# A change to a kernel

A Trainium2 kernel in raw Bass. Each change is traced through the code before it is run; then its result is given, and at the end why.

## The inputs

From the reference program:

~~~python
kernel_name = 'mk_seq_postln_d1_jaxref_r4_21fde0'
_drawn_inputs = setup_inputs
def setup_inputs(seed: int=0):
    np.random.seed(seed)
    _w = jnp.asarray
    def _L0_attn_setup():
        import jax, jax.numpy as jnp
        import numpy as np
        D_MODEL = 512
        NUM_HEADS = 16
        HEAD_DIM = D_MODEL // NUM_HEADS
        def _rotary(x, head_dim):
            T = x.shape[-2]
            pos = jnp.arange(T, dtype=jnp.float32)[:, None]
            dim = jnp.arange(head_dim // 2, dtype=jnp.float32)[None, :]
            angle = pos * (1.0 / jnp.power(10000.0, 2.0 * dim / head_dim))
            cos = jnp.cos(angle)
            sin = jnp.sin(angle)
            x1 = x[..., :head_dim // 2]
            x2 = x[..., head_dim // 2:]
            return jnp.concatenate([x1 * cos - x2 * sin, x2 * cos + x1 * sin], axis=-1)
        key = jax.random.key(seed)
        ks = jax.random.split(key, 9)
        B, T, D, H, HD = (2, 512, D_MODEL, NUM_HEADS, HEAD_DIM)
        s = 1.0 / np.sqrt(D)
        return {'x': jax.random.normal(ks[0], (B, T, D), jnp.float32), 'Wq': jax.random.normal(ks[1], (D, D), jnp.float32) * s, 'bq': jnp.zeros((D,), jnp.float32), 'Wk': jax.random.normal(ks[2], (D, HD), jnp.float32) * s, 'bk': jnp.zeros((HD,), jnp.float32), 'Wv': jax.random.normal(ks[3], (D, HD), jnp.float32) * s, 'bv': jnp.zeros((HD,), jnp.float32), 'Wo': jax.random.normal(ks[4], (D, D), jnp.float32) * s, 'bo': jnp.zeros((D,), jnp.float32)}
    _L0_attn_in = _L0_attn_setup()
    def _L0_ffn_setup():
        import jax, jax.numpy as jnp
        import numpy as np
        EPS = 1e-08
        def _quantize(w):
            gamma = jnp.mean(jnp.abs(w))
            return jnp.clip(jnp.round(w / (gamma + EPS)), -1.0, 1.0)
        def _bitlinear(x, w):
            return jnp.matmul(x, _quantize(w).T)
        key = jax.random.key(seed)
        k1, k2, k3, k4 = jax.random.split(key, 4)
        d, h = (512, 1408)
        x = jax.random.normal(k1, (4, 512, d), dtype=jnp.float32)
        w1 = jax.random.normal(k2, (h, d), dtype=jnp.float32)
        w2 = jax.random.normal(k3, (h, d), dtype=jnp.float32)
        w3 = jax.random.normal(k4, (d, h), dtype=jnp.float32)
        return {'x': x, 'w1': w1, 'w2': w2, 'w3': w3}
    _L0_ffn_in = _L0_ffn_setup()
    _d = {'L0_attn_x': _L0_attn_in['x'], 'L0_attn_Wq': _L0_attn_in['Wq'], 'L0_attn_bq': _L0_attn_in['bq'], 'L0_attn_Wk': _L0_attn_in['Wk'], 'L0_attn_bk': _L0_attn_in['bk'], 'L0_attn_Wv': _L0_attn_in['Wv'], 'L0_attn_bv': _L0_attn_in['bv'], 'L0_attn_Wo': _L0_attn_in['Wo'], 'L0_attn_bo': _L0_attn_in['bo'], 'L0_ffn_w1': _L0_ffn_in['w1'], 'L0_ffn_w2': _L0_ffn_in['w2'], 'L0_ffn_w3': _L0_ffn_in['w3']}
    _x0 = _d['L0_attn_x']
    _d['L0_attn_x'] = jax.random.normal(jax.random.fold_in(jax.random.key(seed), 1), (4, 512, 512), dtype=_x0.dtype)
    del _x0
    return _d
def setup_inputs(seed=0):
    import zlib
    import numpy as np
    out = dict(_drawn_inputs(seed))
    spreads = {'L0_attn_bq': (0.0, 0.553),
     'L0_attn_bk': (0.0, 0.764),
     'L0_attn_bv': (0.0, 0.1),
     'L0_attn_bo': (0.0, 0.1)}
    factors = {}
    for name, (base, spread) in spreads.items():
        noise = np.random.default_rng([zlib.crc32(name.encode()), seed]).standard_normal(out[name].shape)
        drawn = base * np.exp(spread * noise) if base else spread * noise
        out[name] = jnp.asarray(drawn.astype(out[name].dtype))
    for name, factor in factors.items():
        out[name] = (out[name] * factor).astype(out[name].dtype)
    return out
~~~

## The kernel

This version passes the check below. Parts that the changes do not touch are left out, as marked.

~~~python
from contextlib import ExitStack
import numpy as np
import concourse.bass as bass
from concourse import mybir
F32 = mybir.dt.float32
F32R = mybir.dt.float32r
F16 = mybir.dt.float16
I32 = mybir.dt.int32
I8 = mybir.dt.int8
F8 = mybir.dt.float8e4
ALU = mybir.AluOpType
ACT = mybir.ActivationFunctionType
AX = mybir.AxisListType
P = 128
B, T, D, H, F = 4, 512, 512, 16, 1408
HD = D // H
DT = D // P
TT = T // P
HG = H * HD // P
HPG = H // HG
FT = F // P
PAIRS = TT // 2
SCALE = float(HD) ** -0.5
LN_EPS = 1e-5
Q_EPS = 1e-8
W_BYTE = 64.0
W_SCALE = 2.0
H_SCALE = 16.0
U_SCALE = W_SCALE * H_SCALE
G_SCALE = 2 * U_SCALE * W_SCALE
P_SCALE = 2.0 ** 12
V_TOP = 14
EXPONENT = 0x7F800000
PTR = 6
PSLOTS = 4
QR = 4
SUMS = 4
PIECES = 4
FIRST_RING = 4
WARM = 10
UNITS = ["q0", "k", "q1", "q2", "q3"]
FIRST_Q_AT = [3, 7, 11, 15]
FIRST_Q = [(0, 2), (0, 3), (1, 0), (1, 1)]
ABS_AT = [0, 0, 1, 1, 2, 3, 4, 5]
TOTAL_AT = [3, 7]
FIRST_POOL_ROTATES = ("q1", "q2", "q3")
ROUND = 1.5 * 2.0 ** 23
BESIDE = [
    [("vp", 0)],
    [("dn3", -2)],
    [("sums3", -1), ("ctx3", -1)],
    [("q2", 0), ("vs", 0)],
    [("wo0", -1), ("vb", 0)],
    [("wo1", -1)],
    [("q3", 0)],
    [("wo2", -1)],
    [("wo3", -1)],
    [("ht0", -1), ("ht1", -1)],
    [("q0", 1)],
    [("ht2", -1), ("ht3", -1)],
    [("ctx0", 0)],
    [("sums0", 0), ("up0", -1)],
    [("up1", -1)],
    [("up2", -1)],
    [("up3", -1)],
    [("up4", -1)],
    [("up5", -1)],
    [("up6", -1)],
    [("sums1", 0), ("ctx1", 0)],
    [("up7", -1)],
    [("up8", -1)],
    [("up9", -1)],
    [("up10", -1)],
    [("kp", 1)],
    [("dn0", -1)],
    [("ks", 1)],
    [("dn1", -1)],
    [("sums2", 0), ("ctx2", 0)],
    [("q1", 1)],
    [("dn2", -1)],
]
LAST_BESIDE = {10: [], 25: [("wa0", 0), ("sums2", 0)], 26: [("da0", -1)], 27: [("db0", -1)], 28: [("dc0", -1)],
               29: [("ctx2", 0)], 30: [("wa1", 0)], 31: [("wb0", 0), ("wb1", 0)]}
TAIL = ([("dn0", B - 2)] + [(f"wo{t}", B - 1) for t in range(TT)] + [("sums3", B - 1)]
        + [(f"dn{t}", B - 2) for t in range(1, TT)] + [(f"ht{t}", B - 1) for t in range(TT)]
        + [(f"up{f}", B - 1) for f in range(FT)] + [(f"dn{t}", B - 1) for t in range(TT)])
NORMS = [(s, ln, t) for s in range(B - 2) for ln in range(2) for t in range(TT)]
# ... lines 88 to 90 left out
def beside(b, k):
    uses = LAST_BESIDE.get(k, BESIDE[k]) if b == B - 1 else BESIDE[k]
    return [(use, b + of) for use, of in uses if not (use[:2] == "dn" and b + of < 0)
            and not (b == 1 and (use, of) in (("sums3", -1), ("ctx3", -1), ("vp", 0)))]
def up_at(b, k):
    for use, _ in beside(b, k) if k >= 0 else []:
        if use[:2] == "up":
            return int(use[2:])
    return None
def banks_of(use, s):
    kind, n = use[:2], int(use[-1]) if use[-1].isdigit() else 0
    if kind == "up":
        return ["a", "be"[int(use[2:]) % 2]]
# ... lines 104 to 111 left out
    if kind == "ht":
        return [("abeb" if s == B - 1 else "ebeb")[n]]
    if kind in ("kp", "ks", "vp", "vs", "vb"):
        return ["e"]
    if use == "k":
        return ["b"]
    if use[:4] == "sums":
        return ["a" if s == 0 else "s2" if use == "sums3" and s == B - 1 else "e"]
    if use[0] == "q":
        return ["e" if use == "q3" and s else "a"]
    return []
def fill_order():
    fills = {"a": [("q0", 0), ("q1", 0)], "b": [("k", 0)], "e": []}
    fills["a"] += [("q2", 0), ("sums0", 0), ("q3", 0), ("sums1", 0), ("q0", 1), ("sums2", 0), ("q1", 1),
                   ("sums3", 0)]
    fills["e"].append(("vp", 1))
# ... lines 128 to 137 left out
FILLS = fill_order()
def at(bank, use, s):
    return FILLS[bank].index((use, s)) + 1
def norm_count(s, ln, t):
    return NORMS.index((s, ln, t)) + 1
def pool_rotates(s, name):
    return s > 0 or name in FIRST_POOL_ROTATES
def unit_count(s, name):
    return s * len(UNITS) + UNITS.index(name)
def layer(nc, xT, x, wq, small, wo, b_rows, w1, w2, w3, table, out):
    with ExitStack() as ctx:
        def sb(name, shape, dt=F32):
            return ctx.enter_context(nc.sbuf_tensor(name, shape, dt))
        def sem(name):
            return ctx.enter_context(nc.semaphore(name))
# ... lines 153 to 156 left out
        q2 = sb("q2", [P, DT * F], I8)
        q3 = sb("q3", [P, FT * D], I8)
        b_sb = sb("b_sb", [P, HD + D])
        table_sb = sb("table_sb", [P, 2 * T + 2 * P])
# ... lines 161 to 213 left out
        q2v = q2[:, :].bitcast(F8).rearrange("p (k f) -> p k f", k=DT)
        q3v = q3[:, :].bitcast(F8).rearrange("p (f d) -> p f d", f=FT)
        def bank(name, n=1):
            return ctx.enter_context(nc.psum_tensor(name, [P, n * 512], F32))
# ... lines 218 to 234 left out
        abs_total = sem("abs_total")
        total_read = sem("total_read")
        thr_step = sem("thr_step")
        pool_step = sem("pool_step")
        rounded = sem("rounded")
# ... lines 240 to 250 left out
        kv_filled = sem("kv_filled")
        kv_drained = sem("kv_drained")
        cos_done = sem("cos_done")
        swapped = sem("swapped")
# ... lines 255 to 276 left out
        ctx_filled = sem("ctx_filled")
        ctx_done = sem("ctx_done")
        stat_done = sem("stat_done")
        mv_done = sem("mv_done")
# ... lines 281 to 295 left out
        def filled(use, s, n=0):
            name = banks_of(use, s)[n]
            return wide[name][1], at(name, use, s)
        def drained(use, s, n=0):
            name = banks_of(use, s)[n]
            return wide[name][2], at(name, use, s)
        def free(use, s, n=0):
            name = banks_of(use, s)[n]
            return wide[name][2], at(name, use, s) - 1
        def unit_filled(s, name):
            if (s, name) == (1, "k"):
                return kv_filled, 5
            return filled("ks" if name == "k" and s else name, s)
        def unit_drained(s, name):
            if (s, name) == (1, "k"):
                return kv_drained, 5
            return drained("ks" if name == "k" and s else name, s)
        def wide_bank(use, s, n=0):
            return wide[banks_of(use, s)[n]][0]
        def h_of(s):
            return h_last if s == B - 1 else h_sb
        def first_bank(n):
            return (score_banks[0:3] + [b_ps[:, :]])[n % FIRST_RING]
        def pair_banks(i):
            return s_ps[:, i % 2 * 1024:(i % 2 + 1) * 1024].rearrange("p (t k) -> p t k", t=2)
        def pair_of(b, h, i):
            return ((b - 1) * H + h) * PAIRS + i
        def q_slot(b, h):
            n = b * H + h
            if b == 0:
                return n % QR, q_in[n % QR], (n // QR + 1) * 16 * 4
            return n % QR, q_by_pool[n % QR], ((n - H) // QR + 1) * 16 * 4
        def stack(engine, b, h):
            n, name = b * H + h, f"q{h // HPG}"
            slot, stacked, _ = q_slot(b, h)
            if n >= QR:
                engine.wait_ge(scored, (n - QR + 1) * TT)
            engine.wait_ge(hi_done, unit_count(b, name) + 1)
            for r in (0, 2, 1, 3):
                half = (hi, lo)[r % 2]
                if r == 1:
                    engine.wait_ge(lo_done, unit_count(b, name) + 1)
                engine.dma_start(q_st[HD * r:HD * (r + 1), slot, :].bitcast(F32),
                                 half[HD * (h % HPG):HD * (h % HPG + 1), :].bitcast(F32)).then_inc(stacked, 16)
        def stacks_of_last(s, name):
            g = int(name[1:])
            heads = [(s, (g - 1) * HPG + j) if g else (s - 1, H - HPG + j) for j in range(HPG if s or g else 0)]
            return [q_slot(*head)[1:] for head in heads]
        def wide_reciprocals(g):
            return rc[:, g * HPG:(g + 1) * HPG, :].rearrange("p j t -> p t j").unsqueeze(3).broadcast_to(
                [P, TT, HPG, HD])
        def piece(ap, c, pieces=PIECES):
            return ap[:, c * DT * F // pieces:(c + 1) * DT * F // pieces]
        block = ctx.enter_context(nc.Block())
        @block.sync
        def _(sp):
            def load_xT(s):
                if s:
                    sp.wait_ge(*filled("q3", s - 1))
                for half in range(2):
                    cols = slice(half * DT * T // 2, (half + 1) * DT * T // 2)
                    sp.dma_start(xT_sb[:, :, :].rearrange("p k t -> p (k t)")[:, cols],
                                 xT[s, :, cols]).then_inc(xT_in[half], 16)
            def load_x(s):
                sp.dma_start(xb, x[s, :, :].rearrange("(t p) d -> p t d", p=P)).then_inc(x_in, 16)
            def store(s, t):
                if s < B - 1:
                    sp.wait_ge(normed, s * TT + t + 1)
                else:
                    sp.wait_ge(last_normed, t + 1)
                sp.dma_start(out[s, t * P:(t + 1) * P, :], h_of(s)[:, t, :]).then_inc(h_free[t], 16)
            def turn(b, h, i):
                n = pair_of(b, h, i) % PSLOTS
                sp.wait_ge(p_lo, pair_of(b, h, i) + 1)
                sp.wait_ge(ctx_filled, (b * H + h - PTR) // HPG + 1)
                sp.dma_start_transpose(
                    pt_half[:, (b * H + h) % PTR, i, :, :, :, :].rearrange("p s t k q -> p (s t k) q"),
                    p_half[n][:, :, :].rearrange("p s c -> p (s c)")).then_inc(turned[n], 16)
# ... lines 374 to 386 left out
            for h in range(3 * HPG, H):
                stack(sp, 0, h)
            sp.wait_ge(rounded, 2 * PIECES)
            load_x(0)
            sp.dma_start(stage[2], w3).then_inc(w_ffn[2], 16)
# ... lines 392 to 414 left out
        def _(pool):
# ... lines 416 to 418 left out
            def cosines(s, name):
                n = unit_count(s, name)
                pool.wait_ge(*unit_drained(s, name))
                pool.wait_ge(rotated, n)
                pool.tensor_tensor(rot[:, 0, :], raw[:, n % 2, :], cos_sb, ALU.mult).then_inc(cos_done, 1)
            def sines(s, name):
                n = unit_count(s, name)
                pool.wait_ge(swapped, n + 1)
                pool.tensor_tensor(rot[:, 1, :], rot[:, 1, :], sin_sb, ALU.mult).then_inc(sin_done, 1)
                pool.wait_ge(sin_done, n + 1)
                pool.wait_ge(cos_done, n + 1)
                pool.tensor_tensor(rot[:, 1, :], rot[:, 0, :], rot[:, 1, :], ALU.add).then_inc(rotated, 1)
            def rotation(s, name):
                cosines(s, name)
                if pool_rotates(s, name):
                    sines(s, name)
            def round_weight(n, c, place=None):
                w, q = piece(stage[n], c, PIECES), piece((q1, q2, q3)[n], c, PIECES)
                steps = 2 * (n * PIECES + (c if place is None else place))
                pool.tensor_scalar(w, w, thr[:, n, 0:1], ROUND, ALU.mult, ALU.add).then_inc(pool_step, 1)
                pool.wait_ge(pool_step, steps + 1)
                pool.tensor_scalar(w, w, ROUND + 1.0, ROUND - 1.0, ALU.min, ALU.max).then_inc(pool_step, 1)
                pool.wait_ge(pool_step, steps + 2)
                pool.tensor_scalar(q, w, -ROUND, W_BYTE, ALU.add, ALU.mult).then_inc(rounded, 1)
            def inverse_std(s, ln, t):
                n = norm_count(s, ln, t)
                pool.wait_ge(mv_done, n)
                pool.tensor_scalar(rstd[:, ln, t:t + 1], mv[:, ln, t, 1:2], LN_EPS, None,
                                   ALU.add).then_inc(eps_added, 1)
                pool.wait_ge(eps_added, n)
                pool.tensor_tensor(rstd[:, ln, t:t + 1], rstd[:, ln, t:t + 1], nhalf[:, :],
                                   ALU.pow).then_inc(rstd_done, 1)
                if ln == 0 or s < B - 1:
                    pool.wait_ge(rstd_done, n)
                    pool.tensor_scalar(shift[:, ln, t:t + 1], mv[:, ln, t, 0:1], rstd[:, ln, t:t + 1], -1.0, ALU.mult,
                                       ALU.mult).then_inc(shift_done, 1)
            def add_bias(s, t):
                pool.wait_ge(x_in, (s + 1) * 16)
                pool.tensor_tensor(xb[:, t, :], xb[:, t, :], bo_sb, ALU.add).then_inc(bo_added, 1)
            pool.wait_ge(table_in, 16)
            pool.wait_ge(b_in, 16)
            rotation(0, "q0")
            rotation(0, "k")
            pool.wait_ge(lo_done, unit_count(0, "k") + 1)
            rotation(0, "q1")
            rotation(0, "q2")
            pool.wait_ge(thr_step, 2)
            for c in range(PIECES):
                round_weight(0, c)
            rotation(0, "q3")
            pool.wait_ge(thr_step, 2 * 2)
            for c in range(PIECES):
                round_weight(1, c)
            rotation(1, "q0")
            cosines(1, "k")
            stack(pool, 1, 0)
            add_bias(0, 0)
            add_bias(0, 1)
            sines(1, "k")
            add_bias(0, 2)
            add_bias(0, 3)
            for h in range(1, HPG - 1):
                stack(pool, 1, h)
            for b in range(1, B):
                stack(pool, b, 3)
                if b > 1:
                    inverse_std(b - 2, 1, 2)
                rotation(b, "q1")
                if b > 1:
                    inverse_std(b - 2, 1, 3)
                stack(pool, b, 4)
                stack(pool, b, 5)
                rotation(b, "q2")
                stack(pool, b, 6)
                inverse_std(b - 1, 0, 0)
                inverse_std(b - 1, 0, 1)
                stack(pool, b, 7)
                inverse_std(b - 1, 0, 2)
                inverse_std(b - 1, 0, 3)
                if b == 1:
                    pool.wait_ge(thr_step, 2 * 3)
                    round_weight(2, 0, 0)
                    round_weight(2, 2, 1)
                stack(pool, b, 8)
                stack(pool, b, 9)
                rotation(b, "q3")
                if b == 1:
                    round_weight(2, 1, 2)
                    round_weight(2, 3, 3)
                add_bias(b, 0)
                stack(pool, b, 10)
                add_bias(b, 1)
                stack(pool, b, 11)
                add_bias(b, 2)
                add_bias(b, 3)
                for h in range(12, H):
                    stack(pool, b, h)
                if b < B - 1:
                    rotation(b + 1, "q0")
                if b < B - 1:
                    inverse_std(b - 1, 1, 0)
                    stack(pool, b + 1, 0)
                    stack(pool, b + 1, 1)
                    inverse_std(b - 1, 1, 1)
                    rotation(b + 1, "k")
                    stack(pool, b + 1, 2)
            for norm in NORMS[NORMS.index((B - 2, 1, 0)):]:
                inverse_std(*norm)
        @block.scalar
        def _(act):
            for half in range(2):
                rows = slice(half * DT // 2, (half + 1) * DT // 2)
                act.dma_start(wq_sb[:, rows, 0:P],
                              wq[half * D // 2:(half + 1) * D // 2, 0:P].rearrange("(k p) n -> p k n", p=P)).then_inc(
# ... lines 533 to 536 left out
            def unit(s, name):
                n = unit_count(s, name)
                act.wait_ge(cos_done, max(n - 1, 0))
                act.wait_ge(swapped, max(n - 1, 0))
                act.wait_ge(*unit_filled(s, name))
                if name == "k":
                    act.activation(raw[:, n % 2, :], (b_ps if s == 0 else c_ps if s == 1 else e_ps)[:, :], ACT.Identity,
                                   bias=bias[:, HG:HG + 1]).then_inc(unit_drained(s, name)[0], 1)
                else:
                    g = int(name[1:])
                    act.activation(raw[:, n % 2, :], wide_bank(name, s)[:, :], ACT.Identity, bias=bias[:, g:g + 1],
                                   scale=-SCALE).then_inc(unit_drained(s, name)[0], 1)
            def high_half(s, name):
                n = unit_count(s, name)
                act.wait_ge(rotated, n + 1)
                act.wait_ge(lo_done, n)
                for stacked, count in stacks_of_last(s, name):
                    act.wait_ge(stacked, count)
                act.activation(hi[:, :], rot[:, 1, :], ACT.Copy).then_inc(hi_done, 1)
            def key_copy(s):
                if s == 1:
                    act.wait_ge(kv_filled, 4)
                    act.activation(th[:, :], c_ps[:, :], ACT.Copy).then_inc(kv_drained, 1)
                    return
                act.wait_ge(gated, (s - 1) * FT)
                act.wait_ge(*filled("kp", s))
                act.activation(th[:, :], e_ps[:, :], ACT.Copy).then_inc(e_drained, 1)
            def value_copy(s):
                act.wait_ge(*filled("vp", s))
                act.activation(th[:, :], e_ps[:, :], ACT.Copy).then_inc(e_drained, 1)
            def h_rows(s, t):
                act.wait_ge(shift_done, norm_count(s, 0, t))
                if s < B - 1:
                    act.wait_ge(h_free[t], (s + 1) * 16)
                else:
                    act.wait_ge(turned[0], (B - 1) * H * PAIRS // PSLOTS * 16)
                    act.wait_ge(turned[1], (B - 1) * H * PAIRS // PSLOTS * 16)
                act.activation(h_of(s)[:, t, :], xb[:, t, :], ACT.Identity, bias=shift[:, 0, t:t + 1],
                               scale=rstd[:, 0, t:t + 1]).then_inc(h_ready, 1)
            def out_rows(s, t):
                act.wait_ge(shift_done, norm_count(s, 1, t))
                act.activation(h_of(s)[:, t, :], h_of(s)[:, t, :], ACT.Identity, bias=shift[:, 1, t:t + 1],
                               scale=rstd[:, 1, t:t + 1]).then_inc(normed, 1)
            def h_high(s, t):
                act.wait_ge(*filled(f"ht{t}", s))
                act.activation(hT[:, 0, :, t * P:(t + 1) * P],
                               wide_bank(f"ht{t}", s)[:, :].rearrange("p (k t) -> p k t", k=DT),
                               ACT.Copy, scale=H_SCALE).then_inc(h_hi, 1)
            def tanh(s, f):
                act.wait_ge(*filled(f"up{f}", s))
                act.wait_ge(gated, s * FT + f)
                act.activation(th[:, :], a_ps[:, :], ACT.Tanh, scale=0.5 / U_SCALE).then_inc(a_drained, 1)
            def g_high(s, f):
                act.wait_ge(gated, s * FT + f + 1)
                if f in (0, 5) and s == 0:
                    act.wait_ge(rounded, 2 * PIECES + (2 if f == 0 else PIECES))
                elif f == 0:
                    act.wait_ge(*filled("dn3", s - 1))
                act.activation(gT[:, 0, f, :], wide_bank(f"up{f}", s, 1)[:, :], ACT.Copy).then_inc(g_hi, 1)
            def first_exps(h, t):
                n = h * TT + t
                act.wait_ge(maxed, n + 1)
                if t == 0:
                    act.wait_ge(transposed, max(h - 1, 0) * TT)
                act.activation(p_sb[:, h % 2, t, :], first_bank(n), ACT.Exp,
                               bias=sh_sb[:, n % (2 * PSLOTS):n % (2 * PSLOTS) + 1], scale=-1.0,
                               accum_out=sums[:, h, t:t + 1]).then_inc(expd, 1)
            def exps(b, h, t):
                i = pair_of(b, h, t // 2)
                n = i % PSLOTS
                act.wait_ge(maxed, (b * H + h) * TT + (t // 2 + 1) * 2)
                if i >= PSLOTS:
                    act.wait_ge(turned[n], i // PSLOTS * 16)
                else:
                    act.wait_ge(transposed, (H if i else H - 1) * TT)
                act.activation(p_pair[n][:, t % 2, :], pair_banks(h * PAIRS + t // 2)[:, t % 2, :], ACT.Exp,
                               bias=sh_sb[:, 2 * n + t % 2:2 * n + t % 2 + 1], scale=-1.0,
                               accum_out=sums[:, h, t:t + 1]).then_inc(expd, 1)
            def p_high(b, h, i):
                n = pair_of(b, h, i) % PSLOTS
                act.wait_ge(expd, (b * H + h) * TT + (i + 1) * 2)
                act.activation(p_half[n][:, 0, :], p_pair[n].rearrange("p t k -> p (t k)"), ACT.Copy,
                               scale=P_SCALE).then_inc(p_hi, 1)
            def move(h, k):
                act.wait_ge(transposed, h * TT + k + 1)
                if h >= PTR:
                    act.wait_ge(ctx_filled, (h - PTR) // HPG + 1)
                act.activation(pt_sb[:, h % PTR, k, :], t_ps[k % 2], ACT.Copy).then_inc(pt_act, 1)
            def abs_sum(i):
                n, c = divmod(i, SUMS)
                if c == 0:
                    act.wait_ge(w_ffn[n], 16)
                if i == SUMS // 2:
                    act.wait_ge(w1_rest, 16)
                act.activation(piece((q1, q2, q3)[n], c, SUMS).bitcast(F8), piece(stage[n], c, SUMS), ACT.Abs,
                               accum_out=asum[:, n, c:c + 1], saturate=False).then_inc(abs_summed, 1)
            def wide_norms(b, g):
                act.wait_ge(recip_done, b * HG + g + 1)
                act.wait_ge(v_step, 3 * b)
                act.activation(rexp[:, :, :, :], wide_reciprocals(g), ACT.Copy,
                               scale=shrink[:, 0:1]).then_inc(rexp_done, 1)
            def norm_row(b, g):
                act.wait_ge(*filled(f"sums{g}", b))
                act.wait_ge(ctx_done, b * HG + g)
                act.activation(rT[:, :], wide_bank(f"sums{g}", b)[:, :],
                               ACT.Copy).then_inc(drained(f"sums{g}", b)[0], 1)
            def first_heads():
                for h in range(H):
# ... lines 645 to 659 left out
                    if h == 11:
                        unit(1, "k")
                    if h in ABS_AT:
                        abs_sum(ABS_AT.index(h))
                    if ABS_AT.count(h) == 2:
                        abs_sum(ABS_AT.index(h) + 1)
            def heads(b):
                s = b - 1
                for k in range(H * PAIRS):
# ... lines 669 to 679 left out
                    p_high(b, h, i)
                    if k == (2 if b > 1 else 1):
                        norm_row(b - 1, HG - 1)
                    if b == 1 and k in (4, 5, 6, 7):
                        abs_sum(2 * SUMS + (4, 5, 6, 7).index(k))
                    if k == (0 if b > 1 else 1):
                        value_copy(b)
                    if k == 0 and b > 1:
# ... lines 688 to 694 left out
                    if k == 6:
                        unit(b, "q3")
                    if k == 10:
                        high_half(b, "q2")
                    if k == 18:
                        high_half(b, "q3")
                    if k in (6, 7, 9, 10):
                        h_rows(s, (6, 7, 9, 10).index(k))
# ... lines 703 to 729 left out
            act.wait_ge(kv_filled, 1)
            act.activation(th[:, :], c_ps[:, :], ACT.Copy).then_inc(kv_drained, 1)
            act.wait_ge(kv_filled, 2)
            act.activation(vp_sb, e_ps[:, :], ACT.Copy).then_inc(kv_drained, 1)
            unit(0, "k")
            unit(0, "q1")
# ... lines 736 to 753 left out
        def _(dve):
            def thresholds(n):
                dve.wait_ge(abs_total, n + 1)
                dve.tensor_reduce(atot[:, n:n + 1], c_ps[:, 0:SUMS], AX.X, ALU.add).then_inc(total_read, 1)
                dve.wait_ge(total_read, n + 1)
                dve.tensor_scalar(thr[:, n, 1:2], atot[:, n:n + 1], 1.0 / (D * F), Q_EPS, ALU.mult,
                                  ALU.add).then_inc(thr_step, 1)
                dve.wait_ge(thr_step, 2 * n + 1)
                dve.reciprocal(thr[:, n, 0:1], thr[:, n, 1:2]).then_inc(thr_step, 1)
            def pairs(s, name):
                n = unit_count(s, name)
                dve.wait_ge(*unit_drained(s, name))
                dve.wait_ge(lo_done, n)
                dve.stream_shuffle(rot[:, 1, :], raw[:, n % 2, :],
                                   [(i + HD // 2) % HD for i in range(HD)]).then_inc(swapped, 1)
                if not pool_rotates(s, name):
                    dve.wait_ge(swapped, n + 1)
                    dve.tensor_tensor(rot[:, 1, :], rot[:, 1, :], sin_sb, ALU.mult).then_inc(sin_done, 1)
            def rotate(s, name):
                n = unit_count(s, name)
                dve.wait_ge(sin_done, n + 1)
                dve.wait_ge(cos_done, n + 1)
                dve.tensor_tensor(rot[:, 1, :], rot[:, 0, :], rot[:, 1, :], ALU.add).then_inc(rotated, 1)
# ... lines 777 to 795 left out
            def values(s):
                dve.wait_ge(*filled("vs", s))
                dve.tensor_tensor(v_sb[:, :, :], e_ps[:, 0:TT * HD].rearrange("p (t d) -> p t d", t=TT),
                                  bv_sb.unsqueeze(1).broadcast_to([P, TT, HD]), ALU.add).then_inc(e_drained, 1)
                dve.wait_ge(*drained("vs", s))
                dve.tensor_reduce(vmax[:, :], v_sb[:, :, :], AX.XY, ALU.max,
                                  apply_absolute_value=True).then_inc(v_sized, 1)
            def value_power(s):
                dve.wait_ge(*filled("vb", s))
                dve.tensor_scalar(power[:, :], e_ps[:, 0:1], 2.0 ** -80, 2.0 ** 100, ALU.max,
                                  ALU.min).then_inc(e_drained, 1)
# ... lines 807 to 821 left out
            def h_low(s, t):
                name = banks_of(f"ht{t}", s)[0]
                dve.wait_ge(h_hi, s * TT + t + 1)
                dve.scalar_tensor_tensor(out=hT[:, 1, :, t * P:(t + 1) * P],
                                         in0=wide[name][0][:, :].rearrange("p (k t) -> p k t", k=DT),
                                         scalar=H_SCALE, in1=hT[:, 0, :, t * P:(t + 1) * P], op0=ALU.mult,
                                         op1=ALU.subtract).then_inc(wide[name][2], 1)
            def gate(s, f):
                u_ps = wide_bank(f"up{f}", s, 1)
                dve.wait_ge(*filled(f"up{f}", s, 1))
                dve.wait_ge(*drained(f"up{f}", s))
                dve.scalar_tensor_tensor(out=u_ps[:, :], in0=th[:, :], scalar=1.0, in1=u_ps[:, :],
                                         op0=ALU.add, op1=ALU.mult).then_inc(gated, 1)
            def g_low(s, f):
                dve.wait_ge(g_hi, s * FT + f + 1)
                dve.tensor_tensor(gT[:, 1, f, :], wide_bank(f"up{f}", s, 1)[:, :], gT[:, 0, f, :],
                                  ALU.subtract).then_inc(drained(f"up{f}", s, 1)[0], 1)
            def stats(s, ln, t, rows):
                dve.bn_stats(stat[:, ln, t, :], rows).then_inc(stat_done, 1)
                dve.wait_ge(stat_done, norm_count(s, ln, t))
                dve.bn_aggr(mv[:, ln, t, :], stat[:, ln, t, :]).then_inc(mv_done, 1)
            def norm(s, t):
                dve.wait_ge(rstd_done, norm_count(s, 1, t))
                dve.tensor_scalar(h_of(s)[:, t, :], h_of(s)[:, t, :], mv[:, 1, t, 0:1], rstd[:, 1, t:t + 1],
                                  ALU.subtract, ALU.mult).then_inc(last_normed, 1)
            def ffn_out(s, t):
                dve.wait_ge(*filled(f"dn{t}", s))
                h = h_of(s)
                dve.scalar_tensor_tensor(out=h[:, t, :], in0=wide_bank(f"dn{t}", s)[:, :],
                                         scalar=1.0 / G_SCALE, in1=h[:, t, :], op0=ALU.mult,
                                         op1=ALU.add).then_inc(drained(f"dn{t}", s)[0], 1)
                dve.wait_ge(*drained(f"dn{t}", s))
                stats(s, 1, t, h[:, t, :])
            def attended(s, t):
                dve.wait_ge(bo_added, s * TT + t + 1)
                dve.wait_ge(*filled(f"wo{t}", s))
                dve.tensor_tensor(xb[:, t, :], wide_bank(f"wo{t}", s)[:, :], xb[:, t, :],
                                  ALU.add).then_inc(drained(f"wo{t}", s)[0], 1)
                dve.wait_ge(*drained(f"wo{t}", s))
                stats(s, 0, t, xb[:, t, :])
            def first_max(h, t):
                n = h * TT + t
                dve.wait_ge(scored, n + 1)
                dve.tensor_reduce(sh_sb[:, n % (2 * PSLOTS):n % (2 * PSLOTS) + 1], first_bank(n), AX.X,
                                  ALU.min).then_inc(maxed, 1)
            def row_max(b, h, i):
                n = pair_of(b, h, i) % PSLOTS
                dve.wait_ge(scored, (b * H + h) * TT + (i + 1) * 2)
                dve.tensor_reduce(sh_sb[:, 2 * n:2 * n + 2], pair_banks(h * PAIRS + i), AX.X,
                                  ALU.min).then_inc(maxed, 2)
            def p_low(b, h, i):
                n = pair_of(b, h, i) % PSLOTS
                dve.wait_ge(p_hi, pair_of(b, h, i) + 1)
                dve.scalar_tensor_tensor(out=p_half[n][:, 1, :], in0=p_pair[n].rearrange("p t k -> p (t k)"),
                                         scalar=P_SCALE, in1=p_half[n][:, 0, :], op0=ALU.mult,
                                         op1=ALU.subtract).then_inc(p_lo, 1)
            def move(h, k):
                dve.wait_ge(transposed, h * TT + k + 1)
                if h >= PTR:
                    dve.wait_ge(ctx_filled, (h - PTR) // HPG + 1)
                dve.tensor_copy(pt_sb[:, h % PTR, k, :], t_ps[k % 2]).then_inc(pt_dve, 1)
            def reciprocals(b, g):
                dve.wait_ge(expd, b * H * TT + (g + 1) * HPG * TT)
                hs = slice(g * HPG, (g + 1) * HPG)
                dve.wait_ge(rexp_done, b * HG + g)
                dve.reciprocal(rc[:, hs, :], sums[:, hs, :]).then_inc(recip_done, 1)
                if b == 0:
                    dve.wait_ge(recip_done, b * HG + g + 1)
                    dve.tensor_copy(rexp[:, :, :, :], wide_reciprocals(g)).then_inc(rexp_done, 1)
            def normalise(b, g):
                dve.wait_ge(ctx_filled, b * HG + g + 1)
                dve.wait_ge(*drained(f"sums{g}", b))
                dve.tensor_tensor(cx[:, g, :], c_ps[:, :], rT[:, :], ALU.mult).then_inc(ctx_done, 1)
            def first_heads():
                for h in range(H):
# ... lines 897 to 926 left out
            def heads(b):
                s, r = b - 1, b - 2
                for k in range(H * PAIRS):
# ... lines 930 to 970 left out
                    if k == 11:
                        halves(b, "q2")
                        pairs(b, "q3")
                    if k == 10:
                        h_low(s, 0)
# ... lines 976 to 983 left out
                    if k == 19:
                        halves(b, "q3")
                    if k == 26 and b < B - 1:
                        pairs(b + 1, "q0")
# ... lines 988 to 1005 left out
            dve.tensor_tensor(v_sb[:, :, :], c_ps[:, 0:TT * HD].rearrange("p (t d) -> p t d", t=TT),
                              bv_sb.unsqueeze(1).broadcast_to([P, TT, HD]), ALU.add).then_inc(kv_drained, 1)
            first_heads()
            for b in range(1, B):
# ... lines 1010 to 1034 left out
        def _(pe):
            def project_q(s, g, tiles=range(DT)):
                name = f"q{g}"
                if tiles[0] == 0:
                    pe.wait_ge(*free(name, s))
                    if s and g == 0:
                        for half in range(2):
                            pe.wait_ge(xT_in[half], (s + 1) * 16)
                for k in tiles:
                    mm = pe.matmul(wide_bank(name, s)[:, :], wq_sb[:, k, g * P:(g + 1) * P], xT_sb[:, k, :],
                                   start=(k == 0), stop=(k == DT - 1))
                if tiles[-1] == DT - 1:
                    mm.then_inc(filled(name, s)[0], 1)
            def parts(ps, w, done):
                for k in range(DT):
                    mm = pe.matmul(ps[HD * k:HD * (k + 1), :], w[:, k, :], xT_sb[:, k, :],
                                   start=True, stop=True)
                mm.then_inc(done, 1)
            def turn_values(ps, vp, done):
                for t in range(TT):
                    mm = pe.matmul(ps[:, t * HD:(t + 1) * HD], vp[:, t * P:(t + 1) * P], eye4_sb[:, 0:HD],
                                   start=True, stop=True)
                mm.then_inc(done, 1)
            def key_parts(s):
                pe.wait_ge(*free("kp", s))
                parts(e_ps, wk_sb, e_filled)
            def keys(s):
                pe.wait_ge(*free("ks", s))
                pe.matmul(e_ps[:, :], eye4_sb, th[:, :], start=True, stop=True).then_inc(e_filled, 1)
            def value_parts(s):
                pe.wait_ge(*free("vp", s))
                parts(e_ps, wv_sb, e_filled)
            def values(s):
                pe.wait_ge(*free("vs", s))
                turn_values(e_ps, th, e_filled)
            def value_bound(s):
                pe.wait_ge(*free("vb", s))
                pe.wait_ge(v_sized, s)
                pe.matmul(e_ps[:, 0:1], ones[:, :], vmax[:, :], start=True, stop=True).then_inc(e_filled, 1)
            def turn_h(s, t):
                pe.wait_ge(h_ready, s * TT + t + 1)
                pe.wait_ge(*free(f"ht{t}", s))
                for k in range(DT):
                    mm = pe.transpose(wide_bank(f"ht{t}", s)[:, k * P:(k + 1) * P], h_of(s)[:, t, k * P:(k + 1) * P],
                                      id_sb)
                mm.then_inc(filled(f"ht{t}", s)[0], 1)
            def project_out(s, t, groups=range(HG)):
                ps = wide_bank(f"wo{t}", s)[:, :]
                if groups[0] == 0:
                    pe.wait_ge(*free(f"wo{t}", s))
                for g in groups:
                    pe.wait_ge(ctx_done, s * HG + g + 1)
                    mm = pe.matmul(ps, cx[:, g, t * P:(t + 1) * P], wo_sb[:, g, :],
                                   start=(g == 0), stop=(g == HG - 1))
                if groups[-1] == HG - 1:
                    mm.then_inc(filled(f"wo{t}", s)[0], 1)
            def up(s, f):
                for half, w in enumerate((q1v, q2v)):
                    ps = wide_bank(f"up{f}", s, half)
                    pe.wait_ge(*free(f"up{f}", s, half))
                    if f == 0 and half == 0:
                        pe.wait_ge(rounded, 2 * PIECES)
                        for t in range(TT):
                            pe.wait_ge(*drained(f"ht{t}", s))
# ... lines 1099 to 1103 left out
            def down(s, t, tiles=range(FT)):
                ps = wide_bank(f"dn{t}", s)
                if tiles[0] == 0:
                    pe.wait_ge(*free(f"dn{t}", s))
                    pe.wait_ge(rounded, 3 * PIECES)
                for f in tiles:
                    if t == 0 or s == B - 1:
# ... lines 1111 to 1116 left out
            def first_score(h, t):
                n = h * TT + t
                pe.wait_ge(expd, max(n - FIRST_RING + 1, 0))
                if n == FIRST_RING - 1:
                    pe.wait_ge(*unit_drained(0, "k"))
                slot, stacked, count = q_slot(0, h)
                if t == 0:
                    pe.wait_ge(stacked, count)
                if n == 0:
                    pe.wait_ge(lo_done, unit_count(0, "k") + 1)
                pe.matmul(first_bank(n), q_st[:, slot, t * P:(t + 1) * P], k_st[:, 0, :],
                          start=True, stop=True).then_inc(scored, 1)
            def score(b, h, i):
                slot, stacked, count = q_slot(b, h)
                n = h * PAIRS + i
                if (b, n) == (1, 0):
                    pe.wait_ge(expd, H * TT - 2)
                else:
                    pe.wait_ge(expd, b * H * TT + max(2 * n - 2, 0))
                if (b, n) == (1, 1):
                    pe.wait_ge(pt_act, 2 * H)
                if i == 0:
                    pe.wait_ge(stacked, count)
                if n == 0:
                    pe.wait_ge(lo_done, unit_count(b, "k") + 1)
                for t in (2 * i, 2 * i + 1):
                    pe.matmul(pair_banks(n)[:, t % 2, :], q_st[:, slot, t * P:(t + 1) * P], k_st[:, b % 2, :],
                              start=True, stop=True).then_inc(scored, 1)
            def turn(h, k):
                pe.wait_ge(expd, (h + 1) * TT)
                if k % 2 == 0:
                    pe.wait_ge(pt_act, h * 2 + k // 2)
                else:
                    pe.wait_ge(pt_dve, h * 2 + k // 2)
                for t in range(TT):
                    mm = pe.transpose(t_ps[k % 2][:, t * P:(t + 1) * P], p_sb[:, h % 2, t, k * P:(k + 1) * P],
                                      id_sb)
                mm.then_inc(transposed, 1)
            def turn_sums(b, g):
                pe.wait_ge(rexp_done, b * HG + g + 1)
                pe.wait_ge(*free(f"sums{g}", b))
                for t in range(TT):
                    mm = pe.transpose(wide_bank(f"sums{g}", b)[:, t * P:(t + 1) * P],
                                      rexp[:, t, :, :].rearrange("p j d -> p (j d)"), id_sb)
                mm.then_inc(filled(f"sums{g}", b)[0], 1)
            def first_context(g, blocks):
                for k in blocks:
                    if k == 0:
                        if g == 0:
                            pe.wait_ge(kv_drained, 3)
                        if g < 2:
                            pe.wait_ge(total_read, g + 1)
                        if g == 2:
                            pe.wait_ge(kv_drained, 5)
                        pe.wait_ge(ctx_done, g)
                    if k % 2 == 0:
                        pe.wait_ge(pt_act, (g + 1) * HPG * 2 - 1 + k // 2)
                    else:
                        pe.wait_ge(pt_dve, (g + 1) * HPG * 2 - 1 + k // 2)
                    for j in range(HPG):
                        mm = pe.matmul(c_ps[HD * j:HD * (j + 1), :], v_sb[:, k, :],
                                       pt_sb[:, (g * HPG + j) % PTR, k, :], start=(k == 0), stop=(k == TT - 1))
                if blocks[-1] == TT - 1:
                    mm.then_inc(ctx_filled, 1)
            def context(b, g):
                pe.wait_ge(ctx_done, b * HG + g)
                if (b, g) == (1, 0):
                    pe.wait_ge(total_read, 3)
                pe.wait_ge(v_lo, b)
                for n in range(PSLOTS):
                    pe.wait_ge(turned[n], (pair_of(b, g * HPG, 0) // PSLOTS + HPG * PAIRS // PSLOTS) * 16)
                for k in range(TT):
                    for n in range(2):
                        for m in range(2):
                            for j in range(HPG):
                                mm = pe.matmul(c_ps[HD * j:HD * (j + 1), :], vh[:, m, k, :],
                                               pt_half[:, (b * H + g * HPG + j) % PTR, :, n, :, k, :], start=(k == 0 and n == 0 and m == 0),
                                               stop=(k == TT - 1 and n == 1 and m == 1))
                mm.then_inc(ctx_filled, 1)
            def total(n):
                pe.wait_ge(abs_summed, (n + 1) * SUMS)
                pe.wait_ge(ctx_done, n if n < 2 else HG)
                if n == 0:
                    pe.wait_ge(ones_set, 1)
                    pe.wait_ge(kv_drained, 3)
                pe.matmul(c_ps[:, 0:SUMS], ones[:, :], asum[:, n, :], start=True, stop=True).then_inc(abs_total, 1)
            def part_of_q(h, half):
                for n, last in enumerate(FIRST_Q_AT):
                    if h in (last - 1, last):
                        project_q(*FIRST_Q[n], [2 * (h - last + 1) + half])
            def first_heads():
                for h in range(H):
                    full, after = h % HPG == 0 and h > 0, h % HPG == 1 and h > HPG
                    first_score(h, 0)
                    first_score(h, 1)
                    first_score(h, 2)
                    first_score(h, 3)
                    if after:
                        first_context(h // HPG - 1, [3])
                    if h >= 1:
                        turn(h - 1, 0)
                        turn(h - 1, 1)
                    part_of_q(h, 0)
                    if after:
                        turn_sums(0, h // HPG - 1)
                    if full:
                        first_context(h // HPG - 1, [0])
                    if h >= 1:
                        turn(h - 1, 2)
                    if full:
                        first_context(h // HPG - 1, [1])
                    if h >= 1:
                        turn(h - 1, 3)
                    part_of_q(h, 1)
                    if full:
                        first_context(h // HPG - 1, [2])
                    if h == 10:
                        next_key_parts()
                    if h == 11:
                        next_keys()
                    if h in TOTAL_AT:
                        total(TOTAL_AT.index(h))
            def next_key_parts():
                pe.wait_ge(ctx_done, 2)
                for half in range(2):
                    pe.wait_ge(xT_in[half], 2 * 16)
                parts(c_ps, wk_sb, kv_filled)
            def next_keys():
                pe.wait_ge(kv_drained, 4)
                pe.matmul(c_ps[:, :], eye4_sb, th[:, :], start=True, stop=True).then_inc(kv_filled, 1)
            def last_of_first():
                turn(H - 1, 0)
                turn(H - 1, 1)
                first_context(HG - 1, [0])
                turn(H - 1, 2)
                first_context(HG - 1, [1])
                turn(H - 1, 3)
                first_context(HG - 1, [2])
            def use(name, s):
                kind, n = name[:2], int(name[-1]) if name[-1].isdigit() else 0
                if kind == "up":
                    up(s, int(name[2:]))
# ... lines 1259 to 1314 left out
            pe.wait_ge(table_in, 16)
            pe.wait_ge(kv_drained, 1)
            pe.matmul(b_ps[:, :], eye4_sb, th[:, :], start=True, stop=True).then_inc(b_filled, 1)
            pe.wait_ge(wq_in, 16)
            project_q(0, 1)
            pe.wait_ge(kv_drained, 2)
            turn_values(c_ps, vp_sb, kv_filled)
            first_heads()
# ... lines 1323 to 1349 left out
def table():
    f32 = np.float32
    pairs = np.arange(HD // 2, dtype=f32)
    step = (f32(1) / np.power(f32(10000), f32(2) * pairs / f32(HD))).astype(f32)
    angle = (np.arange(T, dtype=f32)[:, None] * step[None, :]).T
    cos, sin = np.cos(angle).astype(f32), np.sin(angle).astype(f32)
    return np.concatenate([np.tile(np.concatenate([cos, cos]), (HPG, 1)),
                           np.tile(np.concatenate([-sin, sin]), (HPG, 1)),
                           np.eye(P, dtype=f32), np.tile(np.eye(HD, dtype=f32), (HPG, HPG))], axis=1)
def kernel(L0_attn_x, L0_attn_Wq, L0_attn_bq, L0_attn_Wk, L0_attn_bk, L0_attn_Wv, L0_attn_bv, L0_attn_Wo,
# ... lines 1360 to 1362 left out
    def rows(a, tiles):
        return np.ascontiguousarray(a.reshape(tiles, P, -1).transpose(1, 0, 2).reshape(P, -1))
    x = np.asarray(L0_attn_x)
    arrays = {
# ... lines 1367 to 1369 left out
        "small": np.concatenate([rows(np.asarray(L0_attn_Wk), DT), rows(np.asarray(L0_attn_Wv), DT),
                                 np.asarray(L0_attn_bq).reshape(HG, P).T,
                                 np.tile(np.asarray(L0_attn_bk), HPG).reshape(P, 1)], axis=1),
# ... lines 1373 to 1380 left out
    aps = [nc.dram_tensor(f"in_{n}", a.shape, mybir.dt.from_np(a.dtype), kind="ExternalInput").ap()
           for n, a in arrays.items()]
    out = nc.dram_tensor("out", (B, T, D), F32, kind="ExternalOutput").ap()
# ... lines 1384 to 1387 left out
~~~

## The check

Each version is built for the chip and then run in the instruction-level simulator with its race detector on. The run must end, and the outputs must be finite and agree with the reference within bounds. A version can fail by a data race, a semaphore race, a deadlock, NaN or inf, wrong values, a read of memory that it has not written, or a refusal by the build. The simulator fills memory that was never written with NaN and refuses most reads of bytes that still belong to an earlier tile.

## Change 1, to the kernel above

~~~diff
--- before.py
+++ after.py
@@ -41,8 +41,8 @@
 UNITS = ["q0", "k", "q1", "q2", "q3"]
 FIRST_Q_AT = [3, 7, 11, 15]
 FIRST_Q = [(0, 2), (0, 3), (1, 0), (1, 1)]
-ABS_AT = [0, 0, 1, 1, 2, 3, 4, 5]
-TOTAL_AT = [3, 7]
+ABS_AT = [1, 3, 5, 6, 8, 9, 10, 11]
+TOTAL_AT = [7, 11]
 FIRST_POOL_ROTATES = ("q1", "q2", "q3")
 ROUND = 1.5 * 2.0 ** 23
 BESIDE = [
@@ -462,23 +462,20 @@
             pool.wait_ge(lo_done, unit_count(0, "k") + 1)
             rotation(0, "q1")
             rotation(0, "q2")
+            rotation(0, "q3")
             pool.wait_ge(thr_step, 2)
             for c in range(PIECES):
                 round_weight(0, c)
-            rotation(0, "q3")
-            pool.wait_ge(thr_step, 2 * 2)
-            for c in range(PIECES):
-                round_weight(1, c)
             rotation(1, "q0")
             cosines(1, "k")
             stack(pool, 1, 0)
-            add_bias(0, 0)
-            add_bias(0, 1)
             sines(1, "k")
-            add_bias(0, 2)
-            add_bias(0, 3)
+            pool.wait_ge(thr_step, 2 * 2)
+            round_weight(1, 0)
             for h in range(1, HPG - 1):
                 stack(pool, 1, h)
+            for c in range(1, PIECES):
+                round_weight(1, c)
             for b in range(1, B):
                 stack(pool, b, 3)
                 if b > 1:
@@ -486,7 +483,13 @@
                 rotation(b, "q1")
                 if b > 1:
                     inverse_std(b - 2, 1, 3)
+                if b == 1:
+                    add_bias(0, 0)
+                    add_bias(0, 1)
                 stack(pool, b, 4)
+                if b == 1:
+                    add_bias(0, 2)
+                    add_bias(0, 3)
                 stack(pool, b, 5)
                 rotation(b, "q2")
                 stack(pool, b, 6)
~~~

### Trace

1. The diff, hunk by hunk.
 - `ABS_AT` goes from `[0, 0, 1, 1, 2, 3, 4, 5]` to `[1, 3, 5, 6, 8, 9, 10, 11]`. It places `abs_sum(0..7)` on the scalar engine: reads of `stage`, writes of `q1`/`q2` and `asum`, increments of `abs_summed`.
 - `TOTAL_AT` goes from `[3, 7]` to `[7, 11]`. It places `total(0)` and `total(1)` on the tensor engine: `c_ps[:, 0:SUMS]`, `abs_total`, and through it `total_read` and `thr_step`.
 - Pool: `rotation(0, "q3")` moves before the wait `thr_step, 2` (`raw`, `rot`, `rotated`).
 - Pool: `round_weight(1, c)` for all c moves behind `rotation(1, "q0")` and `sines(1, "k")`. Piece 0 comes before `stack(pool, 1, 1)` and pieces 1..3 after `stack(pool, 1, 2)` (`stage[1]`, `q2`, `pool_step`, `rounded`).
 - Pool: `add_bias(0, 0..3)` moves into the b == 1 trip, around `stack(pool, 1, 4)` (`xb`, `bo_added`).

2. The `abs_sum` count. The scalar loop runs `if h in ABS_AT: abs_sum(ABS_AT.index(h))`, with a second call only when the count is 2. Every new entry occurs once. h=1 gives i=0, h=3 gives 1, h=5 gives 2, h=6 gives 3, h=8 gives 4, and h=9, 10, 11 give 5, 6, 7. All eight are issued once in rising order, so `abs_summed` reaches 4 after h=6 and 8 after h=11. `total(0)` at h=7 wants 4 and `total(1)` at h=11 wants 8. Taken alone, the scalar side supplies both.

3. Who waits for the totals on the tensor engine? `first_context` contains
 `if g < 2: pe.wait_ge(total_read, g + 1)`
 inside `if k == 0`. Its first call for g = 0, 1 and 2 is `if full: first_context(h // HPG - 1, [0])`, with `full` true for h % 4 == 0 and h > 0. With HPG = 4, g=0 is called at h=4, g=1 at h=8 and g=2 at h=12.

4. Is `total_read` at 1 when the tensor engine reaches h=4? The printed increment is in `thresholds`:
 `dve.wait_ge(abs_total, n + 1)` and then `dve.tensor_reduce(atot[...], c_ps[:, 0:SUMS], ...).then_inc(total_read, 1)`.
 The first increment needs `abs_total >= 1`. That comes from `pe.matmul(c_ps[:, 0:SUMS], ones, asum[:, n, :], ...).then_inc(abs_total, 1)` in `total(0)`.
 In `first_heads` of the tensor engine the call is `if h in TOTAL_AT: total(TOTAL_AT.index(h))`, at the end of the trip for h.
 - Passing version: `total(0)` ends trip 3, `first_context(0, [0])` in trip 4 waits for 1, `total(1)` ends trip 7, and `first_context(1, [0])` in trip 8 waits for 2. The order fits.
 - Changed version: trips 0..3 issue no total. Trip 4 reaches `pe.wait_ge(total_read, 1)` after `turn(3, 0)`, `turn(3, 1)` and `part_of_q(4, 0)`. `total(0)` stands at the end of trip 7, behind that wait in the same instruction stream.
 The tensor engine's own stream holds the matmul that would release it. The Trainium skill ("The Big Picture") gives each engine its own instruction stream and program counter, so a later instruction of that stream cannot pass the blocked wait. The reordering the skill allows this engine concerns weight loads, not a matmul placed beyond an unsatisfied semaphore wait.

5. Can anything else raise `total_read`? The vector engine's `first_heads` is partly left out, so the positions of its `thresholds` calls cannot be placed. Any such call blocks on `abs_total, 1`, and its position cannot change that. The printed tensor `first_heads` is complete and holds the only two early calls of `total`; `total(2)` waits for `ctx_done, HG`, which is later than context 0. The cycle is: tensor waits on `total_read`, vector on `abs_total`, and that increment lies behind the tensor wait.

6. Do trips 0..3 get as far as trip 4? `first_score` needs `expd` and stacks, and `turn` needs `expd` plus `pt_act`/`pt_dve`. The scalar loop now has fewer sums there: i=0 at h=1 and i=1 at h=3. These wait for `w_ffn[0]` only, since `i == SUMS // 2` (i=2, at h=5) owns the wait on `w1_rest`. If a vector `thresholds(0)` call were early, the vector engine would block sooner, and the outcome would be the same kind of stop.

7. A second suspicion in `total`: `pe.wait_ge(ctx_done, n if n < 2 else HG)`. Were trip 7 reached, `total(0)` would wait for `ctx_done >= 0`, which is always true, while context 0 was completed in trip 5 (`first_context(0, [3])`) and `normalise(0, 0)` reads all of `c_ps`. The `ctx_done` wait in `total(0)` does not order the matmul behind that read. Likewise `total(1)` in trip 11 would wait for `ctx_done >= 1` although context 1 was completed in trip 9. By the `ctx_done` wait alone, that would be an unordered overwrite of a PSUM bank. It lies behind the wait of step 4 and cannot be met first.

8. The c_ps traffic of trips 10 and 11: `next_key_parts` waits for `ctx_done, 2` and fills `c_ps`, and `next_keys` fills it again with `kv_filled` 5. `total(1)` would then follow `next_keys()` in trip 11 with no wait for `kv_drained, 5`, and so could overwrite the keys before `unit(1, "k")` reads them. This is also unreachable.

9. Pool moves. `rotation(0, "q3")` needs q3's drain, and `FIRST_Q_AT` completes `(0, 3)` in trip 7; by then the tensor engine has stopped, so Pool waits as well, as a consequence. For `round_weight(1, c)`, `steps = 2 * (4 + c)` follows the four pieces of weight 0 in order, so `pool_step` counts 9..16 agree. Weight 2 still starts at 16, after all of weight 1. `add_bias(0, t)` keeps order t = 0..3 before `add_bias(1, ...)`, so `bo_added` keeps its numbering. `attended(0, t)` waits on it, while `inverse_std(0, 0, 0)` comes only after `stack(pool, 1, 6)`, behind all four. These counts close.

10. Weighing. The wait at trip 4 is certain on every schedule: `first_context(0, [0])` demands `total_read >= 1` while the only source is three trips later in the same stream. The bank overwrites of steps 7 and 8 come after it. No out-of-order access is visible in trips 0..3. The forecast is a stop with the tensor, vector and then all other engines waiting for ever.

Verdict before the run: it deadlocks (chance of passing: 2 in 100).

### Result

The version deadlocked.

~~~text
DeadlockException: Deadlock detected!
simulate(): machine quiescent with 15 timeline(s) still parked — deadlock:
  Core 0: DVE waits for PE, PE waits for DVE.
  Core 0: DVE is stuck at I-3005 (TensorCopy, kernel.py:885): transposed (Sem149) is 14 and must be >= 16. PE I-4492 (Matmult, kernel.py:1155) would add 1, but comes 9 instructions after I-4482, where PE is stuck; 49 more instructions would add to it.
  Core 0: PE is stuck at I-4482 (EventSemaphore, just before kernel.py:1180): total_read (Sem114) is 0 and must be >= 1. DVE I-3056 (TensorReduce, kernel.p
~~~

## Trying a fix

Step 4 found it: the message's PE stop, `total_read` 0 against 1, is context 0 waiting on `total(0)`, and DVE's `transposed` 14 of 16 follows from it. Steps 7 and 8 name the overwrites of `c_ps` hidden behind. All these waits need the new order.

~~~diff
--- before.py
+++ after.py
@@ -1168,6 +1168,6 @@
                         if g == 0:
                             pe.wait_ge(kv_drained, 3)
-                        if g < 2:
-                            pe.wait_ge(total_read, g + 1)
+                        if g in (1, 2):
+                            pe.wait_ge(total_read, g)
                         if g == 2:
                             pe.wait_ge(kv_drained, 5)
@@ -1199,5 +1199,7 @@
             def total(n):
                 pe.wait_ge(abs_summed, (n + 1) * SUMS)
-                pe.wait_ge(ctx_done, n if n < 2 else HG)
+                pe.wait_ge(ctx_done, n + 1 if n < 2 else HG)
+                if n == 1:
+                    pe.wait_ge(kv_drained, 5)
                 if n == 0:
                     pe.wait_ge(ones_set, 1)
~~~

Contexts 1 and 2 now wait for totals 0 and 1, which precede them; each total waits for the preceding context's drain, and `total(1)` also for the keys' drain. The new risk is trip 11: `total(1)` needs `unit(1, "k")` and the last `abs_sum`, so the left-out `thresholds(1)` call must follow that trip's `first_max` calls, which is likely. The later Pool bias adds are a smaller risk. Chance of passing: 77 in 100.

The patched version passed the check.

The run confirms that the cycle is gone and that no second fault shows with all three added or changed waits; none was tested alone, and the patched version was not run on a chip. "name the overwrites of `c_ps` hidden behind" goes too far: before `total(1)`, trip 10 already waits for `ctx_done, 2` and `abs_summed` 8 comes after the read of the keys, and the overwrite by `total(0)` is not shown. So "All these waits need the new order" is borne out by the code only for the `total_read` waits. The forecast's `thresholds(1)` position is a guess. The patch cures the fault and keeps the whole change.

## Why change 1 failed

The deciding rule comes from the code and the message: a wait cannot be met by an instruction behind it in its own stream, even when the increment passes through another engine. The passing kernel was safe because `TOTAL_AT = [3, 7]` put each total one trip before the context that waited for it. A chip would hang too (not run). The Trainium skill, "Debugging Trainium Hangs", lists unsatisfiable semaphore waits as a cause of hangs.

The trace in hindsight. Step 4 decided it, with the right wait, trip and missing increment.

Step 5 is false in "vector on `abs_total`": the vector engine is parked on `transposed`, before that reduce. The result also settles step 6's doubt about an early `thresholds(0)`.

Step 7 is incomplete in "Likewise `total(1)`": `next_key_parts` in trip 10 already waits for `ctx_done, 2`. Its `total(0)` doubt rests partly on left-out vector lines.

Step 8 is right that `total(1)` has no wait for `kv_drained, 5`, but false in "and so could overwrite the keys": `total(1)` waits for `abs_summed` 8, and `abs_sum(7)` follows `unit(1, "k")` in the scalar queue, which the skill calls strict FIFO. Whether the checker accepts that order alone is not run. Step 10 goes too far in "The bank overwrites of steps 7 and 8": those by `total(1)` are already ordered, and that by `total(0)` is not shown. The patched version waits explicitly for `ctx_done, n + 1` and `kv_drained, 5`, so it has neither doubt.

To carry over. When a producer is moved to a later trip of an engine's loop, list every wait that its increments feed, including waits in that engine's own stream through another engine, and check that each wait in that stream stands after the producer that its count needs. For a wait in another stream, check that the producer needs nothing that stands behind that wait.
